# A change to a kernel

A Trainium2 kernel in Tile. Each change is traced through the code before it is run; then its result is given, and at the end why.

## The inputs

The reference program's inputs, by name, type and shape:

~~~text
x: float32 [4096, 512]
adj: int32 [4096, 4096]
L0_gnn_W: float32 [8, 512, 64]
L0_gnn_a: float32 [8, 128, 1]
L1_gnn_W1: float32 [8, 512, 64]
L1_gnn_a1: float32 [8, 128]
L1_gnn_Wo: float32 [512, 512]
L1_gnn_ao: float32 [1024]
L1_gnn_lin1_w: float32 [512, 1024]
L1_gnn_lin1_b: float32 [1024]
L1_gnn_lin2_w: float32 [1024, 512]
L1_gnn_lin2_b: float32 [512]
~~~

## The kernel

This version passes the check below. Parts that the changes do not touch are left out, as marked.

~~~python
import heapq
import math
from contextlib import ExitStack
import concourse.bass as bass
import concourse.tile as tile
from concourse import mybir
from concourse.bass import ts
from concourse.masks import make_identity
from concourse._compat import with_exitstack
F32 = mybir.dt.float32
BF16 = mybir.dt.bfloat16
I32 = mybir.dt.int32
# ... lines 13 to 15 left out
OP = mybir.AluOpType
# ... lines 17 to 19 left out
P = 128
N = 4096
F = 512
NT = N // P
NB = 512
NBLK = N // NB
NJ = NB // P
FC = F // P
G = 2
MG = 8
HID = 1024
HC = HID // P
# ... lines 32 to 35 left out
HS = 8
# ... lines 37 to 39 left out
GB = 7
KW = 512
FAR = -1e30
WIDE = 21
GT = 4
HW = N // 2
MORE = 4
# ... lines 47 to 49 left out
def tail(lam, k):
# ... lines 51 to 53 left out
    total = 0.0
# ... lines 55 to 58 left out
class Part:
    def __init__(self, t, lo, hi, last):
        self.t, self.lo, self.hi, self.last = t, lo, hi, last
# ... lines 62 to 65 left out
        self.more = MORE if self.folds else 0
        self.top = HW if self.folds else hi
        j = lo
        while j < self.top:
            lim = min(self.top, (j // 1024 + 1) * 1024)
            lam, k = 0.0, j
            while k < lim:
                more = lam + rate(top, k) + (rate(top, k + HW) if self.folds else 0.0)
# ... lines 74 to 93 left out
        self.off = self.n - self.chunks[1]
# ... lines 95 to 137 left out
):
    nc = tc.nc
    st0 = Stage("l0", 8, 64, dest_first=False)
    st1 = Stage("l1", 8, 64, dest_first=True)
    st2 = Stage("l2", 1, 512, dest_first=True)
    const = ctx.enter_context(tc.tile_pool(name="const", bufs=1))
# ... lines 144 to 165 left out
    def load_projection(pool, st, w, a):
        hs, dm = st.heads, st.dim
        w_sb = pool.tile([P, FC, hs, dm], F32, name=f"w_{st.name}")
        for c in range(FC):
            nc.sync.dma_start(w_sb[:, c], w[:, ts(c, P), :].rearrange("k f o -> f k o"))
        wa = pool.tile([P, FC, 2, hs], F32, name=f"wa_{st.name}")
        with tc.tile_pool(name=f"wload_{st.name}", bufs=2) as wp:
            for side in range(2):
                ab = wp.tile([P, hs, dm], F32, name="ab")
                nc.sync.dma_start(ab, a[:, ts(side, dm)].partition_broadcast(P))
                at = side if st.dest_first else 1 - side
                for c in range(FC):
                    prod = wp.tile([P, hs, dm], F32, name="prod")
                    nc.vector.tensor_mul(prod, w_sb[:, c], ab)
                    nc.vector.tensor_reduce(wa[:, c, at, :], prod, AX.X, OP.add)
        return w_sb, wa
# ... lines 182 to 202 left out
    def to_rows(sb, ps, cols, rows, hs):
        flat = cols.rearrange("p h t -> p (h t)")
        total = hs * NT
        for lo in range(0, total, P):
# ... lines 207 to 212 left out
    def row_shifts(st, first):
        hs = st.heads
        with tc.tile_pool(name=f"mx_{st.name}", bufs=1) as big, tc.tile_pool(
            name=f"mx2_{st.name}", bufs=2
        ) as sb, tc.tile_pool(name=f"mxp_{st.name}", bufs=2, space=PSUM) as ps:
# ... lines 218 to 265 left out
    def column_sums(pool, ps, st, hsb):
        w = st.heads * st.width
        cs = pool.tile([P, w], F32, name="cs")
        step = w if w <= 512 else w // 2
        for lo in range(0, w, step):
# ... lines 271 to 278 left out
        tiles = []
# ... lines 280 to 336 left out
    def heads_attention(st, first, nxt, proj_of, finish):
        hs, dm, w = st.heads, st.dim, st.width
        with ExitStack() as pools:
# ... lines 340 to 344 left out
            ps = pools.enter_context(tc.tile_pool(name=f"ps_{st.name}", bufs=1, space=PSUM))
            hsb = load_h(big, st)
            cs = column_sums(big, ps, st, hsb).rearrange("p (h w) -> p h w", h=hs)
            for b in range(NBLK):
# ... lines 349 to 368 left out
                for j in range(NJ):
                    nj = num[:, j]
                    none = sb.tile([P, hs], F32, name="none")
# ... lines 372 to 390 left out
        tiles = [o[:, j, :] for j in range(NJ)]
# ... lines 392 to 397 left out
    with tc.tile_pool(name="pre1", bufs=1) as big, tc.tile_pool(name="pre", bufs=3) as sb, \
            tc.tile_pool(name="prep", bufs=2, space=PSUM) as ps:
# ... lines 400 to 404 left out
    row_shifts(st0, first=True)
# ... lines 406 to 410 left out
    with tc.tile_pool(name="big_l2", bufs=1) as big, tc.tile_pool(name="sb_l2", bufs=2) as sb, \
            tc.tile_pool(name="wk_l2", bufs=2) as wk, \
            tc.tile_pool(name="acc_l2", bufs=1, space=PSUM) as pacc, \
            tc.tile_pool(name="ps_l2", bufs=1, space=PSUM) as ps:
# ... lines 415 to 434 left out
        cs = big.tile([P, FC], F32, name="cs")
        nc.vector.tensor_copy(cs, pcs)
        for b in range(NBLK):
            masks = load_mask(sb, None, b, False)
            acc = [pacc.tile([P, NB], F32, name=f"acc{c}") for c in range(FC)]
            total = sb.tile([P, G, NB], F32, name="total")
# ... lines 441 to 454 left out
            none = sb.tile([P, NB], F32, name="none")
# ... lines 456 to 508 left out
):
    nc = tc.nc
    pts = parts()
    for n, p in enumerate(pts):
        p.first = sum(q.n for q in pts[:n])
        p.at = sum(q.blocks for q in pts[:n])
    total = sum(p.n for p in pts)
    blocks_ = sum(p.blocks for p in pts)
    most = max(p.blocks for p in pts)
    longest = max(p.n for p in pts)
    kmax = max(p.k + p.more for p in pts)
    widest = max(sum(p.n for p in pts if p.t == t) for t in range(NT))
    const = ctx.enter_context(tc.tile_pool(name="sconst", bufs=1))
# ... lines 522 to 528 left out
    nc.vector.tensor_scalar(half_b, ident, 0.5, None, op0=OP.mult)
# ... lines 530 to 532 left out
    nc.gpsimd.memset(share, 1.0 / N)
# ... lines 534 to 536 left out
    nc.gpsimd.iota(iota_n, [[1, P]], base=0, channel_multiplier=0, allow_small_or_imprecise_dtypes=True)
# ... lines 538 to 541 left out
    idx = const.tile([P, total], I32, name="idx")
    nl = const.tile([P, total], F32, name="nl")
    hole = const.tile([P, total, 3], BF16, name="hole")
    nc.gpsimd.memset(hole, 0.0)
    s1 = const.tile([P, blocks_ * P], BF16, name="s1")
    class Stage2:
        def __init__(self, name, heads, dim, dest_first):
# ... lines 549 to 551 left out
            self.wide = HF + heads
            self.table = dram.tile([N + 1, self.row], F32, name=f"table_{name}")
# ... lines 554 to 556 left out
    st0 = Stage2("t0", 8, 64, dest_first=False)
    st1 = Stage2("t1", 8, 64, dest_first=True)
    st2 = Stage2("t2", 1, 512, dest_first=True)
    x1_d = dram.tile([N, F], F32, name="sx1_d")
    def load_projection(pool, sb, st, w, a):
        hs, dm = st.heads, st.dim
        st.w = pool.tile([P, FC, 2, st.wide], F32, name=f"sw_{st.name}")
        for c in range(FC):
            for j in range(2):
                mine = st.w[:, c, j, :HF]
                if hs > 1:
                    nc.sync.dma_start(
                        mine.rearrange("p (k o) -> p k o", o=dm),
                        w[ts(j, hs // 2), ts(c, P), :].rearrange("k f o -> f k o"),
                    )
                else:
                    nc.sync.dma_start(mine, w[0, ts(c, P), ts(j, HF)])
        def products(side, c, ab):
            prod = sb.tile([P, 2, HF], F32, name="sprod")
            nc.gpsimd.tensor_mul(
                prod, st.w[:, c, :, :HF], ab.rearrange("p h d -> p (h d)").rearrange("p (j f) -> p j f", j=2)
            )
            return lambda: sums(side, c, prod)
        def sums(side, c, prod):
            d = (side == 1) == st.dest_first
            if hs > 1:
                at = HF if d else HF + hs // 2
                nc.vector.tensor_reduce(
                    st.w[:, c, :, at : at + hs // 2],
                    prod.rearrange("p j (h d) -> p j h d", d=dm), AX.X, OP.add,
                )
            else:
                nc.vector.tensor_reduce(st.w[:, c, int(d), HF:], prod, AX.XY, OP.add)
        abs_ = []
        for side in range(2):
            ab = sb.tile([P, 8 * 64], F32, name="sab", bufs=2).rearrange("p (h d) -> p h d", d=dm)
            nc.sync.dma_start(ab, a[:, ts(side, dm)].partition_broadcast(P))
            abs_.append(ab)
        return [lambda side=side, c=c: products(side, c, abs_[side]) for c in range(FC) for side in range(2)]
    def turn_in(sb, ps, st, src, t):
        pt = ps.tile([P, FC, P], F32, name="pt", tag="ph")
        for c in range(FC):
            nc.tensor.transpose(pt[:, c, :], src[:, ts(c, P)], ident)
# ... lines 600 to 605 left out
    def project_half(ps, st, columns, j, n=P):
        ph = ps.tile([P, st.wide], F32, name="ph")
# ... lines 608 to 612 left out
    def part_out(st, hrow, ph, j, t, n=P):
        hs = st.heads
        part = HF + hs // 2 if hs > 1 else HF + j
        at = j * st.part if hs > 1 else 1 + j * HF
        nc.scalar.copy(hrow[:n, at : at + part], ph[:n, :part])
        if t < NT:
            m = hs // 2 if hs > 1 else 1 - j
            if m:
                nc.scalar.copy(st.s[:, t, j * m : (j + 1) * m], ph[:, st.wide - m :])
    def project_out(sb, st, halves, t, n=P):
# ... lines 623 to 632 left out
        if t < NT:
            for j, ph in enumerate(halves):
                m = hs // 2 if hs > 1 else 1 - j
                if m:
                    nc.scalar.copy(st.s[:, t, j * m : (j + 1) * m], ph[:, st.wide - m :])
    def split_s(sb, st, lo, n):
        shape = [P, n, 2, st.heads]
        s2 = sb.tile([P, 8, 2, HS], F32, name="s2")[:, :n, :, : st.heads]
        nc.vector.tensor_tensor(
# ... lines 642 to 644 left out
            op=OP.mult,
# ... lines 646 to 658 left out
    def mean_of_all_but(pool, ps, st, t):
        rest = pool.tile([P, 2, FC], F32, name="rest_mean")
        for i, (lo, hi) in enumerate(((0, t), (t + 1, NT))):
            if lo < hi:
                nc.vector.tensor_reduce(rest[:, i], st.xparts[:, :, lo:hi], AX.X, OP.add)
            else:
                nc.vector.memset(rest[:, i], 0.0)
        nc.vector.tensor_add(rest[:, 0], rest[:, 0], rest[:, 1])
        nc.vector.tensor_scalar_mul(rest[:, 0], rest[:, 0], 1.0 / N)
        halves = project_in(ps, st, lambda c: rest[:, 0, c : c + 1], 1)
# ... lines 669 to 673 left out
            at = j * st.part if st.heads > 1 else 1 + j * HF
            nc.scalar.copy(mrow[:, at : at + part], ph[:1, :part])
        return mrow
    def finish_mean(ps, st, mrow):
        lo = 0 if st.heads > 1 else 1
        mid = st.row // 2
        for a, b in ((lo, mid), (mid, st.row)):
            pm = ps.tile([P, st.wide], F32, name="ph")
            nc.tensor.matmul(pm[:1, : b - a], share, st.hrow[:, a:b], start=True, stop=True)
            nc.vector.tensor_add(mrow[:, a:b], mrow[:, a:b], pm[:1, : b - a])
        nc.sync.dma_start(st.table[N : N + 1, :], mrow)
    def edge_constants(big):
        frac = big.tile([P, KW], BF16, name="frac")
        nc.gpsimd.memset(frac, 0.0)
        nc.gpsimd.iota(frac[0:1, :], [[1, KW // 64], [0, 64]], base=0, channel_multiplier=0, allow_small_or_imprecise_dtypes=True)
# ... lines 689 to 708 stand in the diff
        own = big.tile([P, 2], F32, name="own_f")
        nc.gpsimd.iota(own, [[0, 2]], base=0, channel_multiplier=1, allow_small_or_imprecise_dtypes=True)
        nc.gpsimd.memset(own[:, 1:2], -1.0)
        own_b = big.tile([P, kmax + 2], BF16, name="own_b")
        nc.gpsimd.memset(own_b, 0.0)
        nc.gpsimd.tensor_copy(own_b[:, kmax:], own)
        before = big.tile([P, P], F32, name="before")
        nc.gpsimd.memset(before, 1.0)
        nc.gpsimd.affine_select(
            before, before, pattern=[[1, P]], compare_op=OP.is_gt, fill=0.0, base=0, channel_multiplier=-1
        )
        nc.gpsimd.memset(before[:HN, HN:], 0.0)
        after = big.tile([P, P], F32, name="after")
        nc.gpsimd.memset(after, -1.0)
        nc.gpsimd.affine_select(
            after, after, pattern=[[-1, P]], compare_op=OP.is_ge, fill=0.0, base=0, channel_multiplier=1
        )
        nc.gpsimd.tensor_copy(before[HN:, HN:], after[HN:, HN:])
        values = {}
        for i, (key, value) in enumerate((
            (8192.0, -8192.0), (2048.0, -2048.0), ("under", 2.0**-12 - 1.0), ("two", -2.0), ("half", -0.5),
        )):
            values[key] = big.tile([P, 1], F32, name=f"value{i}")
            nc.gpsimd.memset(values[key], value)
        def by_parts(name, of, rows=slice(0, P), rest=None):
            out_ = big.tile([P, len(pts)], F32, name=name)
            if rest is not None:
                nc.gpsimd.memset(out_, rest)
            v = 0
            while v < len(pts):
                e = v
                while e < len(pts) and of(pts[e]) == of(pts[v]):
                    e += 1
                nc.gpsimd.memset(out_[rows, v:e], float(of(pts[v])))
# ... lines 743 to 745 left out
        mids = by_parts("mids", lambda p: 1.0 - 2 * p.chunks[1] * P, others, 1.0)
        ends_at = by_parts("ends_at", lambda p: -p.n * P, others, 0.0)
        folded = next(v for v, p in enumerate(pts) if p.more)
        assert all(p.more == MORE for p in pts[folded:])
        nc.gpsimd.tensor_scalar(ends_at[:, folded:], ends_at[:, folded:], -MORE / 2, None, op0=OP.add)
        rooms = {
# ... lines 752 to 754 left out
        nc.gpsimd.memset(rooms["n"][HN:], 4.0 * N * longest)
        return frac, places, iota_e, iota_k, row1, own_b, before, values, mids, ends_at, rooms
    class Clock:
        def __init__(self):
            self.now, self.due, self.count, self.spare, self.idle = 0.0, [], 0, 0.0, []
        def later(self, delay, fn, *args):
            self.count += 1
            heapq.heappush(self.due, (self.now + delay, self.count, fn, args))
        def tick(self, cost):
            end = self.now + cost
            self.spare = min(self.spare + 1.2 * cost, 3.0)
            while True:
                if self.due and self.due[0][0] <= end:
                    at, _, fn, args = heapq.heappop(self.due)
                    self.now = max(self.now, at)
                    fn(*args)
                elif self.idle and self.spare > 0 and self.idle[0][0] <= end:
                    at, cost_, fn, args = self.idle.pop(0)
                    self.now = max(self.now, at)
                    self.spare -= cost_
                    fn(*args)
                else:
# ... lines 777 to 783 stand in the diff
        counts = big.tile([P, nv], F32, name="counts")
        middles = big.tile([P, nv], F32, name="middles")
# ... lines 786 to 791 stand in the diff
        while heavy or light:
            turns_ += heavy[:1] + light[:2]
            heavy, light = heavy[1:], light[2:]
        assert sorted(turns_) == list(range(nv))
        tiles = []
        for v in turns_:
            if pts[v].t not in tiles:
                tiles.append(pts[v].t)
        windows = []
        for v in turns_:
            p = pts[v]
            for w0_ in range(p.lo // 1024 * 1024, p.top, 1024):
                windows.append((v, w0_, max(w0_, p.lo), min(w0_ + 1024, p.top)))
        raws, sgs, keys = {}, {}, {}
        def load(t, h, pieces=1):
            raw = sb.tile([P, HW], I32, name="raw", bufs=4)
            w = HW // pieces
            for i in range(pieces):
                nc.sync.dma_start(raw[:, ts(i, w)], adj[ts(t, P), h * HW + i * w : h * HW + (i + 1) * w])
            raws[t, h] = raw
        def sign(t, h, pieces=1):
            raw = raws.pop((t, h))
            name, bufs = ("sg0", 1) if t == 0 else ("sg", 4)
            sg = sgs[t, h] = sb.tile([P, HW], BF16, name=name, bufs=bufs)
            w = HW // pieces
            for i in range(pieces):
                nc.scalar.activation(sg[:, ts(i, w)], raw[:, ts(i, w)], AF.Sign, bias=values["half"])
            if stream:
                load(*stream.pop(0))
        def fill(i):
# ... lines 822 to 825 left out
            for j in [a] + list(range((a // KW + 1) * KW, b, KW)):
                e, w = min(b, (j // KW + 1) * KW), j // KW
                out_ = key[:, j - w0_ : e - w0_]
                if pts[v].folds:
                    ways = [(half_b, sgs[pts[v].t, 0]), (ident_b, sgs[pts[v].t, 1])]
                    w += N // KW
                else:
                    ways = [(half_b, sgs[pts[v].t, j // HW])]
                for i_, (of, sg) in enumerate(ways):
                    nc.tensor.matmul(out_, of, sg[:, j % HW : j % HW + e - j], start=(i_ == 0), stop=False)
                nc.tensor.matmul(out_, places[:, w], frac[:, j % KW : j % KW + e - j], start=False, stop=True)
            clock.spare -= (1.29 if pts[v].folds else 0.86) * (b - a) / 1024
        def front(v, lst):
            p = pts[v]
            k, more = p.k, p.more
            wide = k + more
            qs = sb.tile([P, kmax + 1], F32, name="qs", bufs=3)[:, : wide + 1]
            off = ends_at[:, v : v + 1]
            signs = sb.tile([P, kmax], BF16, name="signs")[:, :wide]
            balance = sb.tile([P, 2], F32, name="balance")
            if more:
                nc.scalar.activation(lst[:, :more], lst[:, more : 2 * more], AF.Identity, bias=values["two"])
            nc.scalar.activation(signs, lst, AF.Sign, bias=values["under"], accum_out=balance[:, 0:1])
            if more:
                nc.scalar.activation(
                    signs[:, :more], lst[:, :more], AF.Sign, bias=values["under"], accum_out=balance[:, 1:2]
                )
            scale = 2048.0 if more else 8192.0
            nc.scalar.activation(qs[:, :wide], lst, AF.Identity, bias=values[scale], scale=scale)
            deg = sb.tile([P, 1], F32, name="deg")
            nc.gpsimd.tensor_scalar(deg, balance[:, 0:1], 0.5, wide / 2, op0=OP.mult, op1=OP.add)
            sum_ = deg
            if p.lo > 0:
                nc.gpsimd.tensor_add(degsum, degsum, deg)
# ... lines 860 to 867 stand in the diff
                nc.gpsimd.tensor_copy(counts[:, v : v + 1], deg)
            lim = sb.tile([P, 2], F32, name="lim", bufs=3)
            nc.gpsimd.tensor_sub(lim[:, 0:1], mids[:, v : v + 1], counts[:, v : v + 1])
            nc.gpsimd.tensor_mul(lim[:, 1:2], counts[:, v : v + 1], counts[:, v : v + 1])
            if more:
                off = sb.tile([P, 1], F32, name="off")
                nc.gpsimd.tensor_scalar(
                    off, balance[:, 1:2], -0.5, ends_at[:, v : v + 1], op0=OP.mult, op1=OP.add
                )
                both = sb.tile([P, 4], F32, name="both")[:, :more]
# ... lines 878 to 884 stand in the diff
            if more:
                nc.gpsimd.tensor_copy(over[:, 1:3, v], lst[:, more - 1 : more + k : k])
            else:
                nc.gpsimd.tensor_copy(over[:, 1, v : v + 1], lst[:, k - 1 : k])
            clock.later(2.2, middle, v, qs, lim, off)
        def middle(v, qs, lim, off):
            p = pts[v]
            k = p.k + p.more
            prs = ps.tile([P, 1], F32, name="prs", tag="small")
            nc.tensor.matmul(prs, before, counts[:, v : v + 1], start=True, stop=True)
            clock.spare -= 0.3
            nc.scalar.activation(middles[:, v : v + 1], prs, AF.Identity, bias=lim[:, 0:1], scale=-2.0)
            nc.scalar.activation(qs[:, k:], prs, AF.Identity, bias=off, scale=-1.0)
            wide = p.blocks * P
# ... lines 899 to 905 stand in the diff
            shape = [P, 2, k + 1]
            nc.gpsimd.tensor_mul(q2, qs[:, None, :].to_broadcast(shape), half[:, :, None].to_broadcast(shape))
            nc.scalar.copy(rhs[:, :, : k + 1], q2)
# ... lines 909 to 917 stand in the diff
                using.append(1)
                back(*waiting.pop(0))
        def back(v, rhs, rest, lo, per):
            p = pts[v]
            k, c0, nch = p.k + p.more, p.first, p.n
            m = min(per, nch - lo)
            pl = ps.tile([P, m, k + 2], F32, name="pl")
            nc.tensor.matmul(
                pl, ident_b, own_b[:, None, kmax - k :].to_broadcast([P, m, k + 2]), start=True, stop=False
            )
            last = None
            for block, groups, chunks in blocks_in(p, lo, m):
                for of, w in ((rhs, k + 2), (rest, k + 1)):
                    if last:
                        nc.tensor.matmul(*last, start=False, stop=False)
                    clock.spare -= 0.11
                    last = pl[:, chunks, :w], s1[:, ts(p.at + block, P)], of[:, groups, :w]
# ... lines 935 to 946 stand in the diff
            p = pts[v]
# ... lines 948 to 954 stand in the diff
                nc.vector.tensor_tensor(
                    sel, iota_k[:, lo : lo + m, MORE - p.more : MORE + p.k], pl[:, :, k : k + 1].to_broadcast(shape), op=OP.is_equal
                )
                yield cost
                nc.vector.tensor_tensor(sel, sel, pl[:, :, :k], op=OP.mult)
                yield cost
                nc.vector.tensor_reduce(src, sel, AX.X, OP.add)
# ... lines 962 to 983 stand in the diff
            if cost is not None:
                side.append(one)
                clock.tick(cost)
        def maxima(v, cand):
            p, at, chains = pts[v], 0, []
            def chain(part, n_, r, at):
                for q in range(r):
                    nc.vector.max(out=cand[:, at + 8 * q : at + 8 * q + 8], in_=part)
                    yield 0.07 + n_ / 960
                    if q < r - 1:
                        left = sb.tile([P, 224], F32, name="left", bufs=3)[:, :n_]
                        nc.vector.match_replace(
                            out=left, in_to_replace=cand[:, at + 8 * q : at + 8 * q + 8], in_values=part, imm_value=-1.0
                        )
                        part = left
                        yield 0.13 + n_ / 960
            while done[0] < len(windows) and windows[done[0]][0] == v:
# ... lines 1001 to 1004 left out
                for j, n_, r in p.segs:
                    if a <= j < b:
                        todo.append(chain(key[:, j - w0_ : j - w0_ + n_], n_, r, at))
                        at += 8 * r
                while todo:
                    for one in todo[:2]:
                        cost = next(one, None)
                        if cost is None:
                            todo.remove(one)
                        else:
                            yield cost
# ... lines 1016 to 1019 left out
                while signed and signed[0][0] <= i + 2:
                    sign(*signed.pop(0)[1:])
        def rounds(n, v, cand):
            p = pts[v]
            k, more = p.k, p.more
            size = cand.shape[1]
            r8 = 8 * p.segs[0][2]
            skip = sum(n_ <= r8 for _, n_, _ in p.segs)
            last = cand.rearrange("p (s e) -> p s e", e=r8)[:, skip:, r8 - 1]
            nc.vector.tensor_reduce(over[:, 0, v : v + 1], last, AX.X, OP.max)
            yield 0.1
            lst_ = sb.tile([P, kmax], F32, name="lst", bufs=4)[:, : more + k]
            lst = lst_[:, more:]
            for q in range(k // 8):
                nc.vector.max(out=lst[:, ts(q, 8)], in_=cand)
                yield 0.07 + size / 960
                if q < k // 8 - 1:
                    nc.vector.match_replace(
                        out=cand, in_to_replace=lst[:, ts(q, 8)], in_values=cand, imm_value=-1.0
                    )
# ... lines 1040 to 1045 stand in the diff
        for g, (v, _, a, _) in enumerate(windows):
            for h in range(2) if pts[v].folds else [a // HW]:
                if (pts[v].t, h) not in [x[1:] for x in signed]:
                    signed.append((g + (pts[v].t == 0 and h == 1), pts[v].t, h))
        stream = [x[1:] for x in signed]
        t0_ = tiles[0]
        for t, h in [stream.pop(0) for _ in range(2)]:
            raws[t, h] = sb.tile([P, HW], I32, name="raw", bufs=4)
            sgs[t, h] = sb.tile([P, HW], BF16, name="sg", bufs=4)
        for i in range(HW // KW):
            for h in range(2):
                nc.sync.dma_start(
                    raws[t0_, h][:, ts(i, KW)], adj[ts(t0_, P), h * HW + i * KW : h * HW + (i + 1) * KW]
                )
        for i in range(HW // KW):
            for h in range(2):
                nc.scalar.activation(
# ... lines 1063 to 1071 stand in the diff
        fill(1)
        for n, v in enumerate(turns_):
            p = pts[v]
            size = sum(8 * r for _, _, r in p.segs)
            tag, bufs = ("cand0", 1) if p.t == 0 else ("candl", 1) if size > 128 else ("cand", 3)
            while len(lists) > 2 or any((pts[q].t == 0) == (p.t == 0) and sum(8 * r for _, _, r in pts[q].segs) > 128 for q in lists if size > 128):
                step()
            cand = sb.tile([P, size], F32, name="cand", bufs=bufs, tag=tag)
            for cost in maxima(v, cand):
                clock.tick(cost)
                if side:
                    step()
            lists.append(v)
            side.append(rounds(n, v, cand))
        while side or clock.due or clock.idle:
            if side:
                step()
# ... lines 1089 to 1094 stand in the diff
        nc.vector.tensor_scalar(over[:, 4], starts, 1.5, None, op0=OP.is_gt)
        worst = big.tile([P, 2], F32, name="worst")
        nc.vector.tensor_reduce(worst[:, 0:1], over, AX.XY, OP.max)
        nc.vector.tensor_scalar(worst[:, 0:1], worst[:, 0:1], 1.0, None, op0=OP.is_ge)
        pt = ps.tile([P, nv], F32, name="pt_n", tag="small")
        nc.tensor.matmul(pt[:1], ones, counts, start=True, stop=True)
        full = big.tile([1, nv], F32, name="full")
        nc.vector.tensor_tensor(full, pt[:1], rooms["all"][:1], op=OP.is_gt)
        nc.vector.memset(worst[:, 1:2], 0.0)
        nc.vector.tensor_reduce(worst[:1, 1:2], full, AX.X, OP.max)
        nc.vector.tensor_add(worst[:, 0:1], worst[:, 0:1], worst[:, 1:2])
        pf = ps.tile([P, 1], F32, name="prs", tag="small")
        nc.tensor.matmul(pf[:1], worst[:, 0:1], ones, start=True, stop=True)
        nc.vector.tensor_copy(flag, pf[:1])
    def blocks_in(p, lo, m):
        out = []
        for i in range(p.blocks):
            mine = [(g, c - lo) for g, c in enumerate((i, p.off + i)) if i < p.chunks[g] and lo <= c < lo + m]
            if len(mine) == 2:
                out.append((i, slice(0, 2), slice(mine[0][1], mine[1][1] + 1, p.off)))
            elif mine:
                g, c = mine[0]
                out.append((i, slice(g, g + 1), slice(c, c + 1)))
        return out
    class Unit:
        def __init__(self, t, runs, slots):
# ... lines 1121 to 1123 left out
            self.first = self.last = False
        def cut(self, m):
# ... lines 1126 to 1128 left out
            one.first, two.last = self.first, self.last
            return [one, two]
        def pick(self, a, base=0):
            at = 0
            for first, n in self.runs:
                yield slice(at, at + n), a[:, first - base : first - base + n]
                at += n
    def units_of(order):
        units = []
        for t in order:
            own = [
                Unit(t, [(p.first + i, n) for i, n in runs], slots)
                for p in pts if p.t == t for runs, *slots in p.units()
            ]
            own[0].first = own[-1].last = True
            units += own
        return units
    def parts_of(t):
        return [p for p in pts if p.t == t]
    most_slots = max(len(u.slots[0]) + len(u.slots[1]) for u in units_of(range(NT)))
    class Attention:
# ... lines 1150 to 1152 left out
        def gather(self, u):
            u.g = self.gp()
            for k, c in enumerate(u.chunks):
                nc.gpsimd.indirect_dma_start(
# ... lines 1157 to 1159 left out
                    in_offset=bass.IndirectOffsetOnAxis(ap=idx[:, c : c + 1], axis=0),
                    bounds_check=N,
                    oob_is_err=False,
                )
        def spread(self, t):
            st, hs = self.st, self.st.heads
            base, n = parts_of(t)[0].first, sum(p.n for p in parts_of(t))
            wide = n > WIDE
            for name, of in (("s", self.s), ("ls", self.ls)):
                of[t] = self.wk.tile(
                    [P, widest if wide else WIDE, hs], F32, name=f"{name}{hs}",
                    tag=f"{name}w" if wide else name, bufs=1 if wide else 3,
                )[:, :n]
            def scores(p, lo):
                pss = self.ps.tile([P, 20, 3, hs], F32, name="pss")
                m = min(20, p.n - lo)
                nc.tensor.matmul(
                    pss[:, :m], ident_b,
                    hole[:, p.first + lo : p.first + lo + m, :, None].to_broadcast([P, m, 3, hs]),
# ... lines 1179 to 1188 left out
                return p.first - base + lo, pss[:, :m]
# ... lines 1190 to 1196 left out
            last = scores(*cuts[-1])
            def rest():
                collect(*last)
                flat = self.s[t].rearrange("p m h -> p (m h)")
                nc.vector.scalar_tensor_tensor(
                    self.ls[t].rearrange("p m h -> p (m h)"), flat, ALPHA, flat, op0=OP.mult, op1=OP.max
                )
            return rest
        def weights(self, u):
            hs, base = self.st.heads, parts_of(u.t)[0].first
# ... lines 1207 to 1213 left out
            for at, s in u.pick(self.s[u.t], base):
                nc.vector.tensor_add(zd[:, at], by(s), d[:, at])
            nc.vector.scalar_tensor_tensor(z, z, ALPHA, z, op0=OP.mult, op1=OP.max)
            for at, ls in u.pick(self.ls[u.t], base):
# ... lines 1218 to 1225 left out
        def add(self, u):
            hs, n = self.st.heads, u.n
            if u.first:
                self.acc[u.t] = self.pacc.tile([P, 2, F], F32, name="acc")
                left = [sum(p.chunks[h] for p in pts if p.t == u.t) for h in range(2)]
                self.seen[u.t] = [0, 0], left
            sm = self.wk.tile([P, most_slots, HN], F32, name="sm")
            node = {k: nl[:, c : c + 1] for k, c in enumerate(u.chunks)}
            seen, left = self.seen[u.t]
            todo, at = [], 0
            for g, slots in enumerate(u.slots):
                of_g = iota_n[:, g * HN : (g + 1) * HN]
                if hs > 1 and slots:
                    k, n_ = slots[0], len(slots)
                    c = u.chunks[k]
                    assert u.chunks[k : k + n_] == list(range(c, c + n_))
                    shape = [P, n_, HN]
                    nc.vector.tensor_tensor(
                        sm[:, at : at + n_],
                        of_g[:, None, :].to_broadcast(shape),
                        nl[:, c : c + n_, None].to_broadcast(shape),
                        op=OP.is_equal,
                    )
                for i, k in enumerate(slots):
                    if hs == 1:
                        nc.vector.tensor_scalar(
                            sm[:, at + i], of_g, node[k], u.w[:, k], op0=OP.is_equal, op1=OP.mult
                        )
                    seen[g] += 1
                    todo.append((i, g, k, at + i, seen[g] == 1, seen[g] == left[g]))
# ... lines 1256 to 1286 left out
        def normal(self, sb, t):
            o = sb.tile([P, F], F32, name="o")
            acc, rd = self.acc.pop(t), self.den.pop(t)
            if self.st.heads > 1:
                shape = [P, 2, HS // 2, DM]
                nc.vector.tensor_tensor(
# ... lines 1293 to 1295 left out
                    op=OP.mult,
                )
            else:
                nc.vector.tensor_scalar(
                    o.rearrange("p (j f) -> p j f", j=2), acc[:, :, 1 : HF + 1], rd, None, op0=OP.mult
# ... lines 1301 to 1307 left out
    def layernorm(sb, y):
# ... lines 1309 to 1316 left out
        def rest():
            nc.vector.scalar_tensor_tensor(lg, mv[:, 1:2], EPS, r, op0=OP.add, op1=OP.mult)
            nc.vector.scalar_tensor_tensor(lg, lg, -0.5, r, op0=OP.mult, op1=OP.mult)
            nc.vector.scalar_tensor_tensor(r, lg, 1.5, r, op0=OP.add, op1=OP.mult)
            nc.vector.tensor_scalar(y, y, mv[:, 0:1], r, op0=OP.subtract, op1=OP.mult)
        return rest
    def heads_layer(gp, wk, sb, pp, st, nxt, fetch, finish, clear):
        many = [t for i in range(8) for t in (1 + i, NT // 2 - 1 - i)][: NT // 2 - 1]
        order = [t for pair in zip(range(NT - 1, NT // 2, -1), many) for t in pair] + [NT // 2, 0]
        assert sorted(order) == list(range(NT))
        units = units_of(order)
        units[-1:] = units[-1].cut(units[-1].n - 2)
        with tc.tile_pool(name=f"ha_{st.name}", bufs=2, space=PSUM, reuse_waits="tile") as pacc, \
                tc.tile_pool(name=f"hp_{st.name}", bufs=1, space=PSUM, reuse_waits="tile") as one, \
                tc.tile_pool(name=f"hq_{st.name}", bufs=2, space=PSUM, reuse_waits="tile") as ps, \
# ... lines 1332 to 1348 left out
            def norm(t, o, rest):
                rest()
# ... lines 1351 to 1354 left out
            def rows(t, halves):
# ... lines 1356 to 1358 left out
                return (split, lo) if out_.issuperset(range(lo, lo + 8)) else None
            def split(lo):
                split_s(pp, nxt, lo, 8)
            def run(of):
                for way in list(ways):
                    if way[0] is of:
                        ways.remove(way)
                        nxt_ = of(*way[1:])
                        if nxt_:
                            ways.append(nxt_)
            ways, out_ = [], set()
            for i, u in enumerate(units):
# ... lines 1371 to 1386 left out
                if u.first and pos > 0:
                    ways.append((divide, order[pos - 1]))
# ... lines 1389 to 1391 left out
            ways.append((divide, order[-1]))
            while ways:
# ... lines 1394 to 1398 left out
    late = layers.enter_context(tc.tile_pool(name="late", bufs=1, side="right"))
    with ExitStack() as pools:
        big = pools.enter_context(tc.tile_pool(name="eb", bufs=1))
        sb = pools.enter_context(tc.tile_pool(name="es", bufs=2))
        ps = pools.enter_context(tc.tile_pool(name="ep", bufs=1, space=PSUM))
# ... lines 1404 to 1406 left out
        constants = edge_constants(big)
        clock = Clock()
        xsum = big.tile([P, F], F32, name="xsum")
        def weigh(steps, gap, lag):
            for i, make in enumerate(steps):
                clock.later(i * gap, lambda make=make: clock.later(lag, make()))
        xrs = {}
        def ask0(t):
# ... lines 1415 to 1417 left out
        def turn0(t):
# ... lines 1419 to 1428 left out
            ask0(t + 2)
            clock.idle.append((clock.now + 2.0, 1.95, half0, (t, xt, 0)))
        def half0(t, xt, j):
            ph = project_half(pp, st0, lambda c: xt[:, c, :], j)
            clock.later(1.5, out0, t, ph, j)
            if j == 0:
                clock.idle.append((clock.now + 0.5, 1.95, half0, (t, xt, 1)))
        def out0(t, ph, j):
            if j == 0:
                clock.hrow = sb.tile([P, F + HS], F32, name="hrow")
            part_out(st0, clock.hrow, ph, j, t)
            if j == 0:
                return
            nc.sync.dma_start(st0.table[ts(t, P), :], clock.hrow)
            if t % 8 == 7:
                clock.later(0.5, split_s, sb, st0, t - 7, 8)
            if t == NT - 1:
                clock.later(2.0, project_mean, sb, pp, st0, xsum)
            else:
# ... lines 1448 to 1458 stand in the diff
            if n == 22:
                steps = load_projection(late, sb, st2, wo, ao)
                clock.later(20.0, weigh, steps, 4.0, 3.0)
        find_edges(big, sb, ps, pk, constants, clock, between)
    keep = ctx.enter_context(tc.tile_pool(name="lk", bufs=GT, reuse_waits="tile"))
    wk = ctx.enter_context(tc.tile_pool(name="lw", bufs=3, reuse_waits="tile"))
    sb = ctx.enter_context(tc.tile_pool(name="ls", bufs=2, reuse_waits="tile"))
    pp = layers.enter_context(tc.tile_pool(name="lp", bufs=2, side="right", reuse_waits="tile"))
    more = layers.enter_context(tc.tile_pool(name="lg", bufs=GB - GT, side="right", reuse_waits="tile"))
    turns = [0]
    def gp():
        turns[0] += 1
        return (keep if (turns[0] - 1) % GB < GT else more).tile([P, GC, F + HS], F32, name="g")
    def fetch0(t):
# ... lines 1473 to 1475 left out
    def finish0(o, t, xr):
        nc.vector.tensor_add(o, o, xr)
        norm = layernorm(sb, o)
        def rest():
            norm()
            nc.sync.dma_start(x1_d[ts(t, P), :], o)
        return rest
    heads_layer(gp, wk, sb, pp, st0, st1, fetch0, finish0, True)
    heads_layer(gp, wk, sb, pp, st1, st2, lambda t: None, lambda o, t, _: elu(sb, o), False)
    layers.close()
    with tc.tile_pool(name="tb", bufs=1, side="right", reuse_waits="tile") as big, \
            tc.tile_pool(name="ta", bufs=2, space=PSUM, reuse_waits="tile") as pacc, \
            tc.tile_pool(name="tp", bufs=1, space=PSUM, reuse_waits="tile") as ps, tc.manual_schedule():
# ... lines 1489 to 1491 left out
        blocks.insert(3, [NT - 9, 0, NT - 8, NT - 7])
        blocks.append([NT - 10, NT - 11])
        assert sorted(sum(blocks, [])) == list(range(NT))
# ... lines 1495 to 1497 left out
        at = Attention(st2, lambda: keep.tile([P, GC, F + HS], F32, name="g"), wk, pacc, ps)
# ... lines 1499 to 1513 left out
        def turn(t, o):
            b = next(b for b, block in enumerate(blocks) if t in block)
            j, nb = blocks[b].index(t), len(blocks[b])
            if j == 0:
                while any(r[1] == b - 2 and r[0] is first_dense for r in ready):
# ... lines 1519 to 1524 left out
            if j == nb - 1:
                per = HC // nb
                ready.extend((first_dense, b, range(i * per, (i + 1) * per)) for i in range(nb))
# ... lines 1528 to 1532 left out
        def close():
            while open_:
# ... lines 1535 to 1546 left out
        def second_dense(b, j):
# ... lines 1548 to 1556 left out
            def rest():
# ... lines 1558 to 1560 left out
            open_.append(rest)
# ... lines 1562 to 1566 left out
        for last, block in zip(blocks, blocks[1:]):
            chunks = sum(u.n for u in units if u.t in block)
            pace.update((t, 2 * len(last) / chunks) for t in block)
        due, folded = 0.0, None
        for i, u in enumerate(units):
# ... lines 1572 to 1593 left out
            while due >= 1 and ready:
# ... lines 1595 to 1600 left out
        while ready:
# ... lines 1602 to 1604 left out
def gat_stack_kernel(
# ... lines 1606 to 1610 left out
    *rest,
):
# ... lines 1613 to 1615 left out
    sparse_path(tc, flag, x, adj, *rest)
    full = nc.values_load(flag[0:1, 0:1], min_val=0, max_val=P, skip_runtime_bounds_check_because="a sum of 128 zeros and ones")
    with tc.If(full > 0):
        dense_path(tc, x, adj, adj_t, *rest)
def kernel(**inputs):
# ... lines 1621 to 1641 left out
    for name, a in host.items():
        a = np.ascontiguousarray(a)
        arrays[f"in_{name}_dram"] = a
        args.append(
            nc.dram_tensor(f"in_{name}_dram", a.shape, mybir.dt.from_np(a.dtype), kind="ExternalInput").ap()
        )
    args.append(nc.dram_tensor("out_0_dram", (N, F), F32, kind="ExternalOutput").ap())
# ... lines 1649 to 1652 left out
~~~

## The check

Each version is built for the chip and then run in the instruction-level simulator with its race detector on. The run must end, and the outputs must be finite and agree with the reference within bounds. A version can fail by a data race, a semaphore race, a deadlock, NaN or inf, wrong values, a read of memory that it has not written, or a refusal by the build. The simulator fills memory that was never written with NaN and refuses most reads of bytes that still belong to an earlier tile. Tile gives a tile its slot at its first write; tiles of one tag take their slots in the order in which the code first writes them, while other ready work may be reordered; a deadlock over slots is found when the kernel is built. The race detector takes semaphore waits and drains, with what follows from them, as order. Queue order serves between TensorE's matmuls and transposes, except in the row-tile case below; on another engine it does not order a compute instruction's write after an earlier compute instruction's read, whatever the distance. It also counts as data races, when nothing orders them, two engines on one PSUM bank and 32-partition quadrant, reads included; two matmuls from different row tiles of one tiling mode into one bank and quadrant; and two Pool instructions in which different Q7 cores both read or both write the same 16 partitions, the cores being counted from each operand's start partition. A wait on an engine's compute instruction covers its earlier compute instructions. Most reads of SBUF or PSUM bytes last written under another tensor's name are refused, padding included.

## Change 1, to the kernel above

~~~diff
--- before.py
+++ after.py
@@ -689,20 +689,26 @@
         nc.gpsimd.iota(frac[32:33, :], [[0, KW // 64], [1, 64]], base=0, channel_multiplier=0, allow_small_or_imprecise_dtypes=True)
         nc.gpsimd.memset(frac[64:65, :], 1.0)
         places = big.tile([P, (N + HW) // KW, P], BF16, name="places")
-        nc.gpsimd.memset(places, 0.0)
-        nc.gpsimd.memset(places[0:1, : N // KW], 64.0 / 8192)
-        nc.gpsimd.memset(places[32:33, : N // KW], 1.0 / 8192)
-        nc.gpsimd.memset(places[0:1, N // KW :], 64.0 / 2048)
-        nc.gpsimd.memset(places[32:33, N // KW :], 1.0 / 2048)
+        nc.vector.memset(places, 0.0)
+        nc.vector.memset(places[0:1, N // KW :], 64.0 / 2048)
+        nc.vector.memset(places[32:33, N // KW :], 1.0 / 2048)
+        for w in range(HW // KW):
+            nc.vector.memset(places[64:65, N // KW + w], 1.5 + w * KW / 2048)
+        nc.vector.memset(places[0:1, : N // KW], 64.0 / 8192)
+        nc.vector.memset(places[32:33, : N // KW], 1.0 / 8192)
         for w in range(N // KW):
-            nc.gpsimd.memset(places[64:65, w], 0.5 + w * KW / 8192)
-            if w < HW // KW:
-                nc.gpsimd.memset(places[64:65, N // KW + w], 1.5 + w * KW / 2048)
+            nc.vector.memset(places[64:65, w], 0.5 + w * KW / 8192)
         iota_e = big.tile([P, most * P], F32, name="iota_e")
         nc.gpsimd.iota(iota_e, [[1, most * P]], base=0, channel_multiplier=0, allow_small_or_imprecise_dtypes=True)
-        iota_k = big.tile([P, longest, MORE + kmax], F32, name="iota_k")
+        wide_k = max(p.k for p in pts if p.more)
+        iota_k = big.tile([P, longest, MORE + wide_k], F32, name="iota_k")
         nc.gpsimd.iota(iota_k[:, :, :MORE], [[-P, longest], [-1, MORE]], base=-1, channel_multiplier=0, allow_small_or_imprecise_dtypes=True)
-        nc.gpsimd.iota(iota_k[:, :, MORE:], [[-P, longest], [1, kmax]], base=0, channel_multiplier=0, allow_small_or_imprecise_dtypes=True)
+        nc.gpsimd.iota(iota_k[:, :, MORE:], [[-P, longest], [1, wide_k]], base=0, channel_multiplier=0, allow_small_or_imprecise_dtypes=True)
+        iota_0 = big.tile([P, kmax], F32, name="iota_0")
+        nc.gpsimd.iota(iota_0, [[1, kmax]], base=0, channel_multiplier=0, allow_small_or_imprecise_dtypes=True)
+        ahead = big.tile([P, longest], F32, name="ahead")
+        nc.gpsimd.iota(ahead, [[P, longest]], base=0, channel_multiplier=0, allow_small_or_imprecise_dtypes=True)
+        iota_k = iota_k, iota_0, ahead
         row1 = big.tile([P, 2], F32, name="row1")
         nc.gpsimd.iota(row1, [[0, 2]], base=1, channel_multiplier=1, allow_small_or_imprecise_dtypes=True)
         nc.gpsimd.tensor_mul(row1, row1, half)
@@ -777,7 +783,7 @@
                     break
             self.now = end
     def find_edges(big, sb, ps, pk, constants, clock, between):
-        frac, places, iota_e, iota_k, row1, own_b, before, values, mids, ends_at, rooms = constants
+        frac, places, iota_e, (iota_k, iota_0, ahead), row1, own_b, before, values, mids, ends_at, rooms = constants
         nv = len(pts)
         over = big.tile([P, 5, nv], F32, name="over")
         nc.vector.memset(over, 0.0)
@@ -786,6 +792,8 @@
         starts = big.tile([P, nv], F32, name="starts")
         ends = big.tile([P, nv], F32, name="ends")
         degsum = big.tile([P, 1], F32, name="degsum")
+        srcs = big.tile([P, total], F32, name="srcs")
+        found, settled = set(), [0, total]
         heavy = [v for v, p in enumerate(pts) if p.t < 8]
         light = [v for v, p in reversed(list(enumerate(pts))) if p.t >= 8]
         turns_ = [light.pop(0)]
@@ -860,8 +868,10 @@
                 sum_ = degsum
             elif not p.last:
                 nc.gpsimd.tensor_copy(degsum, deg)
-            if p.last:
-                none = sb.tile([P, 1], F32, name="none")
+            none = sb.tile([P, 1], F32, name="none")
+            if p.lo == 0 and p.last:
+                nc.gpsimd.tensor_scalar(counts[:, v : v + 1], deg, 1.0, None, op0=OP.max)
+            elif p.last:
                 nc.gpsimd.tensor_scalar(none, sum_, 0.5, None, op0=OP.is_lt)
                 nc.gpsimd.tensor_add(counts[:, v : v + 1], deg, none)
             else:
@@ -878,7 +888,7 @@
                 nc.gpsimd.tensor_scalar(both, lst[:, :more], 1.0, 2048.0, op0=OP.is_ge, op1=OP.mult)
                 nc.gpsimd.tensor_sub(qs[:, more : 2 * more], qs[:, more : 2 * more], both)
             if p.last:
-                nc.gpsimd.tensor_scalar(none, none, float(N), None, op0=OP.mult)
+                nc.gpsimd.tensor_scalar(none, sum_, 0.5, float(N), op0=OP.is_lt, op1=OP.mult)
                 nc.gpsimd.tensor_scalar(
                     qs[:, more : more + 1], qs[:, more : more + 1], 0.0, none, op0=OP.max, op1=OP.add
                 )
@@ -899,7 +909,6 @@
             here = s1[:, p.at * P : p.at * P + wide]
             far = sb.tile([P, most * P], F32, name="far", bufs=1)[:, :wide]
             nc.scalar.activation(far, iota_e[:, :wide], AF.Square, bias=middles[:, v : v + 1], scale=2.0)
-            nc.gpsimd.tensor_scalar(here, far, lim[:, 1:2], None, op0=OP.is_lt)
             rhs = sb.tile([P, 2 * (kmax + 2)], BF16, name="rhs", bufs=3)[:, : 2 * (k + 2)].rearrange("p (h w) -> p h w", h=2)
             rest = sb.tile([P, 2 * (kmax + 1)], BF16, name="rest", bufs=3)[:, : 2 * (k + 1)].rearrange("p (h w) -> p h w", h=2)
             q2 = sb.tile([P, 2 * (kmax + 1)], F32, name="q2")[:, : 2 * (k + 1)].rearrange("p (h w) -> p h w", h=2)
@@ -909,9 +918,13 @@
             nc.gpsimd.tensor_copy(rhs[:, :, k + 1], row1)
             nc.gpsimd.tensor_sub(rest, q2, rhs[:, :, : k + 1])
             per = 512 // (k + 2)
-            for lo in range(0, p.n, per):
-                clock.later(2.0 + 3.5e-3 * wide, queue, v, rhs, rest, lo, per)
-        waiting, using = [], []
+            def compare():
+                nc.vector.tensor_scalar(here, far, lim[:, 1:2], None, op0=OP.is_lt)
+                for lo in range(0, p.n, per):
+                    clock.later(0.5 + 1e-3 * wide, queue, v, rhs, rest, lo, per)
+                yield 0.07 + wide / 960
+            clock.later(1.0 + 1e-3 * wide, side.insert, 0, compare())
+        waiting, using, side = [], [], []
         def queue(*what):
             waiting.append(what)
             if not using:
@@ -935,12 +948,32 @@
             nc.tensor.matmul(*last, start=False, stop=True)
             cs = slice(c0 + lo, c0 + lo + m)
             nc.scalar.copy(nl[:, cs], pl[:, :, k + 1])
-            nc.gpsimd.tensor_scalar(hole[:, cs, 0], nl[:, cs], -0.5, FAR, op0=OP.is_lt, op1=OP.mult)
             kk = None
-            if k >= 100:
+            if not p.more:
                 kk = sb.tile([P, longest], F32, name="kk")[:, :m]
                 nc.scalar.copy(kk, pl[:, :, k])
+                nc.gpsimd.tensor_add(kk, kk, ahead[:, lo : lo + m])
             clock.later(1.6, pick, v, lo, per, pl, kk)
+        def settle(lo, hi):
+            if lo == hi:
+                return
+            assert found.issuperset(range(lo, hi))
+            past = sb.tile([P, (total + 1) // 2], F32, name="past", bufs=1)[:, : hi - lo]
+            nc.gpsimd.tensor_scalar(hole[:, lo:hi, 0], nl[:, lo:hi], -0.5, FAR, op0=OP.is_lt, op1=OP.mult)
+            nc.gpsimd.tensor_scalar(past, nl[:, lo:hi], -0.5, 2.0 * N, op0=OP.is_lt, op1=OP.mult)
+            nc.gpsimd.tensor_add(past, past, srcs[:, lo:hi])
+            nc.gpsimd.tensor_copy(idx[:, lo:hi], past)
+        def settle_all():
+            lo = settled[0]
+            while lo < settled[1] and lo in found:
+                lo += 1
+            hi = settled[1]
+            while hi > lo and hi - 1 in found:
+                hi -= 1
+            for a, b in ((settled[0], lo), (hi, settled[1])):
+                for c in range(a, b, total // 2):
+                    settle(c, min(c + total // 2, b))
+            settled[:] = [lo, hi]
         def pick(v, lo, per, pl, kk):
             side.insert(0, picks(v, lo, per, pl, kk))
         def picks(v, lo, per, pl, kk):
@@ -948,7 +981,7 @@
             k, c0, nch = p.k + p.more, p.first, p.n
             m = min(per, nch - lo)
             cs = slice(c0 + lo, c0 + lo + m)
-            src = sb.tile([P, longest], F32, name="src")[:, :m]
+            src = srcs[:, cs]
             sel = sb.tile([P, 512], F32, name="sel", bufs=1)[:, : m * k].rearrange("p (m k) -> p m k", k=k)
             if kk is None:
                 shape, cost = [P, m, k], 0.07 + m * k / 960
@@ -962,22 +995,19 @@
             else:
                 for c in range(m):
                     nc.vector.scalar_tensor_tensor(
-                        sel[:, c], iota_k[:, lo + c, MORE : MORE + k], kk[:, c : c + 1], pl[:, c, :k],
+                        sel[:, c], iota_0[:, :k], kk[:, c : c + 1], pl[:, c, :k],
                         op0=OP.is_equal, op1=OP.mult, accum_out=src[:, c : c + 1],
                     )
                     cost = 0.3
                     if c < m - 1:
                         yield cost
-            past = sb.tile([P, longest], F32, name="past")[:, :m]
-            nc.gpsimd.tensor_scalar(past, nl[:, cs], -0.5, 2.0 * N, op0=OP.is_lt, op1=OP.mult)
-            nc.gpsimd.tensor_add(past, past, src)
-            nc.gpsimd.tensor_copy(idx[:, cs], past)
+            found.update(range(cs.start, cs.stop))
             if waiting:
                 clock.later(0.4, back, *waiting.pop(0))
             else:
                 using.pop()
             yield cost
-        side, lists = [], []
+        lists = []
         def step():
             one = side.pop(0)
             cost = next(one, None)
@@ -1040,6 +1070,8 @@
                     yield 0.13 + size / 960
             front(v, lst_)
             between(n)
+            if n in (nv - 12, nv - 4):
+                settle_all()
             lists.remove(v)
         done = [0]
         signed = []
@@ -1063,9 +1095,9 @@
                     sgs[t0_, h][:, ts(i, KW)], raws[t0_, h][:, ts(i, KW)], AF.Sign, bias=values["half"]
                 )
         del signed[:2]
-        between(-1)
         for _ in range(2):
             load(*stream.pop(0))
+        between(-1)
         while signed[0][0] <= 3:
             sign(*signed.pop(0)[1:])
         fill(0)
@@ -1089,6 +1121,8 @@
             else:
                 clock.spare = 1.0
                 clock.tick(0.5)
+        settle_all()
+        assert settled[0] == settled[1]
         nc.vector.tensor_add(starts, counts, middles)
         nc.vector.tensor_sub(ends, counts, middles)
         nc.vector.tensor_tensor(over[:, 3], ends, rooms["n"], op=OP.is_gt)
@@ -1448,11 +1482,10 @@
                 clock.idle.append((clock.now, 0.95, turn0, (t + 1,)))
         def between(n):
             if n < 0:
-                weigh(load_projection(big, sb, st0, w0, a0), 1.4, 2.8)
-            if n == 0:
-                clock.later(9.0, ask0, 0)
-                clock.later(9.0, ask0, 1)
-                clock.idle.append((clock.now + 12.0, 0.95, turn0, (0,)))
+                clock.later(5.0, weigh, load_projection(big, sb, st0, w0, a0), 1.4, 2.8)
+                clock.later(12.0, ask0, 0)
+                clock.later(12.0, ask0, 1)
+                clock.idle.append((clock.now + 18.0, 0.95, turn0, (0,)))
             if n == 14:
                 steps = load_projection(late, sb, st1, w1, a1)
                 clock.later(20.0, weigh, steps, 4.0, 3.0)
~~~

### Trace

1. The hunks, in order.
 - `edge_constants`: the `places` memsets go from Pool to Vector and are reordered. `iota_k` narrows to `MORE + wide_k`. `iota_0` [P, kmax] and `ahead` [P, longest] are new, and `iota_k` becomes a tuple.
 - `find_edges`: unpacks the tuple, and adds `srcs` [P, total], `found` and `settled`.
 - `front`: `none` is allocated every time, `counts` uses a max when one part is the whole tile, and the second `none` comes from `sum_`.
 - `middle`: the comparison into `here` (`s1`) becomes a Vector generator `compare`, queued later. `side` is created earlier.
 - `back`: `kk` is made for every part without `more`, with `ahead` added. The `hole` write leaves.
 - `settle` and `settle_all` are new, writing `hole` and `idx` in ranges through `past` (bufs=1).
 - `picks` writes `srcs[:, cs]`. `rounds` calls `settle_all` twice, and the end calls it once.
 - `between(-1)` moves after two loads and takes over the `ask0`/`turn0` start.

2. Do the `places` memsets leave the same values? The zero fill comes first. Row 0 and row 32 get columns `: N // KW` (8) and `N // KW :` (4) separately. Row 64 gets 8 + 4 columns: 0.5 + w/16 for w = 0..7 and 1.5 + w/4 for w = 0..3. All of these are exact in bf16. The overlapping writes start at partitions 0, 32 and 64, all on Vector, and Tile tracks them by access. Values and coverage are unchanged.

3. Is every slice of the new iotas in bounds? Folded parts read `iota_k[..., MORE - p.more : MORE + p.k]`, with `p.k <= wide_k` by the max over `p.more`. Other parts have `p.more == 0`, so k = p.k <= kmax and `iota_0[:, :k]` fits. `ahead[:, lo : lo + m]` ends at p.n <= longest. Every element of each array is written by its iota.

4. Is the equality the same? The old test was j - 128(lo+c) == kk. The new one is j == kk + 128(lo+c). For c = 0, lo = 0 nothing is added; for column 5, 640 is added. These are small whole numbers in fp32, so both sides are exact. Parts with k < 100 and no `more` now use the per-column form. Its inputs are `iota_0` in SBUF, scalar `kk` in SBUF and `pl` in PSUM. The Trainium skill's PSUM page allows one tensor input from PSUM, and there is one. Folded parts with k >= 100, if any, use the broadcast form, where m*k <= 512 because `per = 512 // (k + 2)`.

5. `kk` is written by Scalar, changed in place on Pool in SBUF, then read by Vector. Tile adds the waits, and Pool never touches `pl`. Only one `back` chain runs, because `if not using` gates it and `picks` starts the next after its last instruction is written. Two `kk` slots suffice.

6. `front`: for `p.lo == 0 and p.last`, max(deg, 1) equals deg + (deg < 0.5) for deg = 0, 1, 2. Is `none` read unwritten there? Under `if p.last`, `tensor_scalar(none, sum_, 0.5, float(N), is_lt, mult)` writes it before its use as a scalar. For a later last part it is first the 0/1 flag, read by `tensor_add`, then overwritten: Pool to Pool on the same rows, tracked. For a part that is not last it is never written and takes no slot, since a slot comes at the first write.

7. `compare` holds `here`, `far` and `lim` by closure, each bound per call. `side.insert(0, gen)` runs from the heap, whose entries differ in `count`, so functions are never compared. `step` pops it, emits the comparison, appends it and ticks; the next visit gives None and drops it. The `queue` events are scheduled inside `compare` after the `s1` write, so every matmul of `back` is written after its `s1` operand. The output is bf16 ones and zeros in SBUF and the scalar is fp32, which is legal for Vector.

8. `far` has bufs=1 and its reader is now emitted later. Could `middle(v2)` write the next `far` before `compare(v1)` is in the code? That needs two middles within about 1.0 + 0.001*wide µs, plus the wait for a step. Then the second Square on Scalar waits for `compare(v1)` on Vector. A cycle needs a Vector instruction ahead of `compare(v1)` that depends on the second Square or on Scalar work behind it.

9. Candidates for that: `max` reads keys whose signs are emitted about two windows ahead (`signed[0][0] <= i + 2`), so they are normally before it. `picks` depends on the `nl`/`kk` copies of a `back`, and comes 1.6 µs after that `back`. It gets ahead of `compare(v1)` only if a `back` falls after the second Square and `1.0 + 1e-3 * wide` exceeds the gap plus 1.6, so wide must be above 600 with fronts nearly together. Each front follows a full set of rounds interleaved with maxima of other parts, normally several µs apart. The part sizes are in lines left out, so this stays a possible narrow deadlock, not a shown one.

10. Does emitting a slot's next write before the last reader fail by itself? The `sprod` tiles show otherwise: with gap 1.4 and lag 2.8 the third product (heap count lower at the tie) is emitted before the first `sums`. If that pool's two buffers apply, Pool simply waits on Vector. Only a true cycle would hang. `lim`, with three buffers, lives until `compare`, a few µs more.

11. `settle_all`, first trip: settled = [0, total]; lo climbs while found, and hi falls while hi - 1 is found. Pieces are at most total//2, and `past` is (total+1)//2 wide, so they fit. Middle trip: it starts from the stored bounds. Last trip: all are found, lo reaches settled[1], hi equals lo, and the assert holds. Is everything found by then? The loop `while side or clock.due or clock.idle` drains every `compare`, `queue`, `back` and `picks`. `found.update` follows the last write to `srcs[:, cs]`, and `nl[:, cs]` was written in `back`.

12. `idx` gets src + 2N for empty places, as before, and gathers start after `find_edges`. `hole[:, lo:hi, 0]` has the old formula, and its other two lanes keep the zero memset. `past` reuse is Pool after Pool, under Tile's waits. `total` is the enclosing `sum(p.n ...)`, with no assignment to it printed in `find_edges`.

13. Start of the projection: the DMAs are emitted at once and `weigh` comes at 5.0. The eight steps run to 5 + 7*1.4 = 14.8, and the last `sums` at 17.6. `turn0(0)` is idle work from 18, and `half0`, with the first matmul to read `st0.w`, is not before 20. Due work is popped before idle work, so every `sums` is written first. `ask0` at 12 precedes `turn0`.

14. Space: `srcs` adds 4*total bytes, `past` about 2*total, `iota_0` 4*kmax and `ahead` 4*longest, while `iota_k` loses longest*(kmax - wide_k)*4 and the old `src` tag and the old `past` slots go. The total cannot be formed from the printed lines.

15. Weighing: values, bounds and emission order close everywhere printed. The riskiest new access is the deferred read of `far` and write of `here`. Its data order is closed by `clock.later(0.5 + 1e-3 * wide, queue, ...)` standing inside `compare` after the comparison. What remains is the slot cycle of step 9 and the space sum. A pass is forecast; a failure would most likely be a build-time deadlock over `far`.

Verdict before the run: it passes the check (chance of passing: 80 in 100).

### Result

The version deadlocked.

~~~text
DeadlockException: Deadlock detected!
Tile far_2866 (needed by I-2867, InstActivation from kernel.py::911) is waiting for a slot of tag 'far' (without tag= or offset=, a tile's tag is its name) of pool 'es' (bufs=1); all of that tag's slots are held by far_2841.
Tile pl_2920 (needed by I-2921, InstMatmult from kernel.py::938) is waiting for a slot of tag 'pl' (without tag= or offset=, a tile's tag is its name) of pool 'ep' (bufs=1); all of that tag's slots are held by pl_2881.
If the tiles on a line above must be live at the same time, raise bufs= for their tag or give some of them another tag.
  line 1682, in kernel: with tile.TileContext(nc) as tc:
~~~

## Trying a fix

Step 9 found this cycle: the Square at line 911 fills `far_2866`, while `far_2841` waits for a `compare` written later. `pl_2920` waits behind `pl_2881`, likely because its Scalar copies stand behind that Square. Writing the Square directly before its comparison removes the cycle without another buffer.

~~~diff
--- before.py
+++ after.py
@@ -908,6 +908,4 @@
             wide = p.blocks * P
             here = s1[:, p.at * P : p.at * P + wide]
-            far = sb.tile([P, most * P], F32, name="far", bufs=1)[:, :wide]
-            nc.scalar.activation(far, iota_e[:, :wide], AF.Square, bias=middles[:, v : v + 1], scale=2.0)
             rhs = sb.tile([P, 2 * (kmax + 2)], BF16, name="rhs", bufs=3)[:, : 2 * (k + 2)].rearrange("p (h w) -> p h w", h=2)
             rest = sb.tile([P, 2 * (kmax + 1)], BF16, name="rest", bufs=3)[:, : 2 * (k + 1)].rearrange("p (h w) -> p h w", h=2)
@@ -920,4 +918,6 @@
             per = 512 // (k + 2)
             def compare():
+                far = sb.tile([P, most * P], F32, name="far", bufs=1)[:, :wide]
+                nc.scalar.activation(far, iota_e[:, :wide], AF.Square, bias=middles[:, v : v + 1], scale=2.0)
                 nc.vector.tensor_scalar(here, far, lim[:, 1:2], None, op0=OP.is_lt)
                 for lo in range(0, p.n, per):
~~~

Each `far` now has its write and its only read side by side in the code, so the next Square always finds the earlier comparison already written, in whichever order `side` runs the generators. No space is added. `middles` and `iota_e` keep their values. What remains is a second cycle over `lim`, `rhs` or `rest`, each with three buffers and a long life, or a fault elsewhere that the build had not reached. Chance of passing: 82 in 100.

The patched version passed the check.

The build gets past the deadlock, and the check passes without more space for `far`. The patch cures the fault, although the patched version was not run on a chip. The Square is no longer written in `middle`, ahead of the comparison's callback. A second buffer for `far` was not tried; it would still force no order between a comparison and a later Square, and the printed lines do not settle its space cost. The instruction that closed the cycle stays unnamed.

## Why change 1 failed

The rule comes from the check's text and the message: a tile takes its slot at its first write, in code order within a tag, and a cycle over slots stops the build. Before the change, the Pool comparison into `here` stood in `middle` directly after the Square. The only reader of `far` was therefore always written before the next `middle` could ask for the slot.

On a chip. The build stops while the instructions are being ordered, so no program exists and nothing reaches a chip.

The trace in hindsight. Step 9 went wrong. It found the right slot and cycle but discounted it with "normally several µs apart" and "wide must be above 600". The first rests on no printed line, and the second treats 1.0 + 1e-3*wide as the time of emission. It is only the time of `side.insert`. The comparison then waits for a `step`, and a later `picks` also uses `side.insert(0, ...)`, so it can jump ahead.

Fronts need not be far apart either. `len(lists) > 2` lets three `rounds` generators share `side`, and `side.append(one)` rotates them, so two can finish close together. Step 8's "within about 1.0 + 0.001*wide µs" leans on the same bound, though it adds the wait for a step.

Step 15 kept the slot cycle open, but its claim that emission order closes "everywhere printed" was false for `far`. The delayed `queue` that it cites orders `s1` before its matmuls and says nothing of the next `far` write. Step 14's open space sum named no fault, and the patched version built.

To carry over. When a change defers the last reader of a tile into a queued callback, look for a line that forces that reader to be emitted before the write that needs its slot again. Without such a line the build deadlocks only if the reader, or something ahead of it, waits for that write or for work behind it, so that must then be ruled out. A modelled delay is not such a line, least of all when other callbacks can be inserted ahead.
